# A change to a kernel

A Trainium2 kernel in Tile for eight cores. Each change is traced through the code before it is run; then its result is given, and at the end why.

## The inputs

From the reference program:

~~~python
kernel_name = 'mk_recurrent_d1_jaxref_r8_b58ba0'
_drawn_inputs = setup_float32
def setup_float32(seed: int=0):
    np.random.seed(seed)
    _w = jnp.asarray
    def _L0_attn_setup():
        import jax, jax.numpy as jnp
        import numpy as np
        EMBED_DIM = 256
        NUM_HEADS = 32
        HEAD_DIM = EMBED_DIM // NUM_HEADS
        BATCH = 2
        SEQ_LEN = 256
        key = jax.random.key(0)
        ks = jax.random.split(key, 5)
        scale = 1.0 / np.sqrt(EMBED_DIM)
        x = jax.random.normal(ks[0], (BATCH, SEQ_LEN, EMBED_DIM), dtype=jnp.float32)
        Wq = jax.random.normal(ks[1], (EMBED_DIM, EMBED_DIM), dtype=jnp.float32) * scale
        Wk = jax.random.normal(ks[2], (EMBED_DIM, EMBED_DIM), dtype=jnp.float32) * scale
        Wv = jax.random.normal(ks[3], (EMBED_DIM, EMBED_DIM), dtype=jnp.float32) * scale
        Wo = jax.random.normal(ks[4], (EMBED_DIM, EMBED_DIM), dtype=jnp.float32) * scale
        return {'x': x, 'Wq': Wq, 'Wk': Wk, 'Wv': Wv, 'Wo': Wo}
    _L0_attn_in = _L0_attn_setup()
    def _L0_ffn_setup():
        import jax, jax.numpy as jnp
        import numpy as np
        N_GROUP = 8
        TOPK_GROUP = 3
        TOP_K = 6
        ROUTED_SCALE = 1.0
        key = jax.random.key(0)
        ks = jax.random.split(key, 8)
        B, S, H, I, E = (2, 256, 256, 128, 32)
        SI = 2 * I
        s = 0.02
        return {'hidden_states': jax.random.normal(ks[0], (B, S, H), jnp.float32), 'gate_weight': jax.random.normal(ks[1], (E, H), jnp.float32) * s, 'w1': jax.random.normal(ks[2], (E, I, H), jnp.float32) * s, 'w2': jax.random.normal(ks[3], (E, H, I), jnp.float32) * s, 'w3': jax.random.normal(ks[4], (E, I, H), jnp.float32) * s, 'sw1': jax.random.normal(ks[5], (SI, H), jnp.float32) * s, 'sw2': jax.random.normal(ks[6], (H, SI), jnp.float32) * s, 'sw3': jax.random.normal(ks[7], (SI, H), jnp.float32) * s}
    _L0_ffn_in = _L0_ffn_setup()
    _d = {'L0_attn_x': _L0_attn_in['x'], 'L0_attn_Wq': _L0_attn_in['Wq'], 'L0_attn_Wk': _L0_attn_in['Wk'], 'L0_attn_Wv': _L0_attn_in['Wv'], 'L0_attn_Wo': _L0_attn_in['Wo'], 'L0_ffn_gate_weight': _L0_ffn_in['gate_weight'], 'L0_ffn_w1': _L0_ffn_in['w1'], 'L0_ffn_w2': _L0_ffn_in['w2'], 'L0_ffn_w3': _L0_ffn_in['w3'], 'L0_ffn_sw1': _L0_ffn_in['sw1'], 'L0_ffn_sw2': _L0_ffn_in['sw2'], 'L0_ffn_sw3': _L0_ffn_in['sw3']}
    _x0 = _d['L0_attn_x']
    _d['L0_attn_x'] = jax.random.normal(jax.random.fold_in(jax.random.key(0), 1), (8, 512, 256), dtype=_x0.dtype)
    del _x0
    return _d
def setup_float32(seed=0):
    import zlib
    import numpy as np
    out = dict(_drawn_inputs(seed))
    spreads = {}
    factors = {'L0_attn_Wq': 7.196,
     'L0_attn_Wk': 7.267,
     'L0_attn_Wv': 7.167,
     'L0_attn_Wo': 7.189,
     'L0_ffn_gate_weight': 8.0,
     'L0_ffn_w1': 8.0,
     'L0_ffn_w2': 8.0,
     'L0_ffn_w3': 8.0,
     'L0_ffn_sw1': 7.606,
     'L0_ffn_sw2': 7.551,
     'L0_ffn_sw3': 7.53}
    for name, (base, spread) in spreads.items():
        noise = np.random.default_rng([zlib.crc32(name.encode()), seed]).standard_normal(out[name].shape)
        drawn = base * np.exp(spread * noise) if base else spread * noise
        out[name] = jnp.asarray(drawn.astype(out[name].dtype))
    for name, factor in factors.items():
        out[name] = (out[name] * factor).astype(out[name].dtype)
    return out
def setup_inputs():
    return {k: jnp.asarray(v).astype(jnp.bfloat16) for k, v in setup_float32(0).items()}
~~~

## The kernel

This version passes the check below.

~~~python
import numpy as np
import concourse.bass as bass
import concourse.tile as tile
from concourse import mybir
from concourse.masks import make_identity
BF = mybir.dt.bfloat16
F32 = mybir.dt.float32
F32R = mybir.dt.float32r
ALU = mybir.AluOpType
ACT = mybir.ActivationFunctionType
X = mybir.AxisListType.X
GROUPS = [list(range(8))]
ALL = ("core_a", "core_b", "hbm")
def input_shard_spec():
    return {
        "L0_attn_x": (ALL, None, None),
        "L0_ffn_w1": (ALL, None, None),
        "L0_ffn_w2": (ALL, None, None),
        "L0_ffn_w3": (ALL, None, None),
        "L0_ffn_sw1": (ALL, None),
        "L0_ffn_sw2": (ALL, None),
        "L0_ffn_sw3": (ALL, None),
        "L0_attn_Wv": (ALL, None),
    }
ENG = mybir.EngineType
NTANH = 3
def kernel(tc: tile.TileContext, ins: dict, outs: list) -> None:
    nc = tc.nc
    with tc.manual_schedule(engines={ENG.PE, ENG.Activation, ENG.DVE, ENG.Pool, ENG.SP}):
        _body(tc, nc, ins, outs[0])
def _body(tc, nc, ins, out):
    from contextlib import ExitStack
    x_d = ins["L0_attn_x"]
    act = nc.scalar.activation
    ISC = float(1.0 / np.sqrt(8.0))
    V, P_, T = nc.vector, nc.gpsimd, nc.tensor
    with ExitStack() as st:
        sb = st.enter_context(tc.sbuf_pool(name="sb", bufs=1))
        wk = st.enter_context(tc.sbuf_pool(name="wk", bufs=3))
        dr = st.enter_context(tc.tile_pool(name="dr", bufs=1, space=bass.MemoryType.DRAM))
        ps_m = st.enter_context(tc.psum_pool(name="ps_m", bufs=2))
        ps_h = st.enter_context(tc.psum_pool(name="ps_h", bufs=2))
        ps_y = st.enter_context(tc.psum_pool(name="ps_y", bufs=2))
        def S(name, shape, dt=BF):
            return sb.tile(shape, dt, name=name)
        gw = S("gw", [32, 256])
        xb = S("xb", [128, 4, 256])
        w1n = S("w1n", [128, 4, 256])
        w3n = S("w3n", [128, 4, 256])
        w2n = S("w2n", [128, 4, 2, 128])
        wq, wkk, wo = [S(n, [128, 2, 256]) for n in ("wq", "wkk", "wo")]
        sw1, sw3, sw2, wv = [S(n, [32, 256]) for n in ("sw1", "sw3", "sw2", "wv")]
        ones = S("ones", [128, 128])
        ident = S("ident", [128, 128])
        identr = S("identr", [128, 128], F32R)
        zer = S("zer", [128, 256])
        scr = S("scr", [128, 1], F32)
        epst = S("epst", [128, 1], F32)
        wsend = S("wsend", [128, 4, 768])
        wa0 = S("wa0", [128, 8, 512])
        wb0 = S("wb0", [128, 8, 256])
        wall = [None] + [S(f"wall{c}", [128, 8, 768]) for c in range(1, 4)]
        ssend = S("ssend", [128, 8, 32])
        sall = S("sall", [128, 8, 8, 32])
        shT = S("shT", [128, 8, 256])
        cebc = S("cebc", [128, 32, 512])
        s_sb = S("s_sb", [128, 4, 256])
        pieces = [(0, 2), (2, 1), (3, 1)]
        osb = [S(f"osb{i}", [128, n, 256]) for i, (j0, n) in enumerate(pieces)]
        oall = [S(f"oall{i}", [128, 8, n, 256]) for i, (j0, n) in enumerate(pieces)]
        ld = nc.sync.dma_start
        nc.scalar.dma_start(out=gw[:], in_=ins["L0_ffn_gate_weight"][:, :])
        ld(out=xb[:], in_=x_d[0, :, :].rearrange("(p j) e -> p j e", j=4))
        w1v = ins["L0_ffn_w1"].rearrange("e i h -> i e h")
        w3v = ins["L0_ffn_w3"].rearrange("e i h -> i e h")
        w2v = ins["L0_ffn_w2"].rearrange("e (k p) i -> p e k i", p=128)
        def ldw(ld, a, b):
            ld(out=w1n[:, a:b], in_=w1v[:, a:b])
            ld(out=w3n[:, a:b], in_=w3v[:, a:b])
            for e in range(a, b):
                ld(out=w2n[:, e], in_=w2v[:, e])
        def ldk(t, key):
            ld(out=t[:], in_=ins[key].rearrange("(k p) f -> p k f", p=128))
        ldw(ld, 0, 1)
        ldk(wkk, "L0_attn_Wk")
        ldk(wq, "L0_attn_Wq")
        ldw(ld, 1, 2)
        for t, key in ((sw1, "L0_ffn_sw1"), (sw3, "L0_ffn_sw3"), (sw2, "L0_ffn_sw2"), (wv, "L0_attn_Wv")):
            ld(out=t[:], in_=ins[key][:, :])
        ldw(ld, 2, 4)
        ldk(wo, "L0_attn_Wo")
        cc = st.enter_context(tc.collective(
            replica_groups=GROUPS, shared_outs=[w[:] for w in [wa0, wb0, sall] + wall[1:] + oall], sems=10))
        V.memset(zer[:], 0.0)
        V.memset(scr[:], 1.0)
        V.memset(ones[:], 1.0)
        V.memset(epst[:], 1e-5)
        act(out=scr[:], in_=scr[:], func=ACT.Sqrt)
        make_identity(nc, ident[:])
        P_.tensor_copy(out=identr[:], in_=ident[:])
        wps = ps_m.tile([128, 256], F32, name="wps", tag="m")
        def warm(n, wps):
            for _ in range(n):
                T.matmul(wps[:], zer[:, 0:128], zer[:], start=True, stop=True)
        warm(10, wps)
        rr = [0]
        def hp(shape, dt, name):
            rr[0] += 1
            k = rr[0] % 3
            if k == 0:
                return ps_m.tile(shape, dt, name=name, tag="m")
            return ps_h.tile(shape, dt, name=name, tag=("h1", "h3")[k - 1])
        def cp(eng, o, i):
            if eng is nc.scalar:
                eng.copy(out=o, in_=i)
            else:
                eng.tensor_copy(out=o, in_=i)
        def transposes(blocks, dst, eng, name, alloc=None):
            n = len(blocks)
            w = blocks[0].shape[0]
            p = (alloc or hp)([128, n, w], BF, name)
            for q, b in enumerate(blocks):
                T.transpose(p[:, q, :], b, ident[:w, :w])
            cp(eng, dst, p[:])
        def mp(shape, dt, name):
            return ps_m.tile(shape, dt, name=name, tag="m")
        def yp(shape, dt, name):
            return ps_y.tile(shape, dt, name=name, tag="y")
        gT = S("gT", [128, 2, 32])
        xrT = S("xrT", [128, 2, 512])
        for k in range(2):
            transposes([xb[:, j, k * 128 : (k + 1) * 128] for j in range(4)],
                       xrT[:, k, :].rearrange("p (j t) -> p j t", j=4), nc.scalar, f"xrp{k}")
            if k == 0:
                transposes([gw[:, q * 128 : (q + 1) * 128] for q in range(2)], gT[:], nc.scalar, "gTp")
        st6 = S("st6", [128, 4, 6], F32)
        mv = S("mv", [128, 4, 2], F32)
        for j in range(4):
            V.bn_stats(out=st6[:, j, :], in_=xb[:, j, :])
        for j in range(4):
            V.bn_aggr(out=mv[:, j, :], in_=st6[:, j, :])
        rstd = S("rstd", [128, 4], F32)
        std = S("std", [128, 4], F32)
        act(out=std[:], in_=mv[:, :, 1], func=ACT.Sqrt, bias=epst[:])
        def wblocks(c):
            b = [w1n[:, c, k * 128 : (k + 1) * 128] for k in range(2)]
            b += [w3n[:, c, k * 128 : (k + 1) * 128] for k in range(2)]
            return b + [w2n[:, c, k, :] for k in range(2)]
        def weights(c, eng, alloc=None):
            transposes(wblocks(c), wsend[:, c, :].rearrange("p (q i) -> p q i", q=6), eng, f"wp{c}", alloc)
        winc = [None] * 6
        def wsendout(c):
            dst, src = {0: (wa0, wsend[:, 0, 0:512]), 4: (wb0, wsend[:, 0, 512:768]),
                        5: (sall, ssend[:].rearrange("p q i -> p (q i)"))}.get(c) or (wall[c], wsend[:, c, :])
            d = dst[:].rearrange("p r q i -> p r (q i)") if c == 5 else dst[:]
            winc[c] = cc.remote_dma_broadcast_einops(d, src, remote_sem=cc.sems[c], repeat="R p f -> S p R f")
        def wwait(c):
            dst = {0: wa0, 4: wb0, 5: sall}.get(c) or wall[c]
            cc.wait_inc(cc.sems[c], winc[c], acquire=[dst[:]])
            if c == 5:
                P_.tensor_copy(out=shT[:].rearrange("p q (r i) -> p q r i", r=8),
                               in_=sall[:].rearrange("p r q i -> p q r i"))
        xc = S("xc", [128, 3, 256], F32)
        P_.tensor_tensor(out=xc[:], in0=xb[:, 1:4, :], in1=mv[:, 1:4, 0:1].to_broadcast([128, 3, 256]),
                         op=ALU.subtract)
        b0 = wblocks(0)
        transposes(b0[:4], wsend[:, 0, 0:512].rearrange("p (q i) -> p q i", q=4), nc.vector, "wp0a")
        transposes(b0[4:], wsend[:, 0, 512:768].rearrange("p (q i) -> p q i", q=2), nc.scalar, "wp0b")
        act(out=scr[:], in_=scr[:], func=ACT.Exp)
        wsendout(0)
        wsendout(4)
        lg_ps = hp([128, 5, 32], F32, "lg_ps")
        for k in range(2):
            T.matmul(lg_ps[:, 4, :], ones[:], gT[:, k, :], start=(k == 0), stop=(k == 1))
        for j in range(4):
            for k in range(2):
                T.matmul(lg_ps[:, j, :], xrT[:, k, j * 128 : (j + 1) * 128], gT[:, k, :],
                         start=(k == 0), stop=(k == 1))
        w1_ps = yp([128, 6, 128], BF, "w1_ps")
        for q, b in enumerate(wblocks(1)):
            T.transpose(w1_ps[:, q, :], b, ident[:])
        wps2 = yp([128, 256], F32, "wps2")
        warm(18, wps2)
        V.reciprocal(out=rstd[:], in_=std[:])
        nmr = S("nmr", [128, 4], F32)
        V.scalar_tensor_tensor(out=nmr[:], in0=mv[:, :, 0], scalar=-1.0, in1=rstd[:], op0=ALU.mult, op1=ALU.mult)
        mg = S("mg", [128, 4, 32], F32)
        V.tensor_tensor(out=mg[:], in0=lg_ps[:, 4:5, :].to_broadcast([128, 4, 32]),
                        in1=mv[:, :, 0:1].to_broadcast([128, 4, 32]), op=ALU.mult)
        xnr = S("xnr", [128, 4, 256], F32R)
        xnT = S("xnT", [128, 2, 512])
        P_.tensor_tensor(out=xnr[:, 1:4, :], in0=xc[:], in1=rstd[:, 1:4].unsqueeze(2).to_broadcast([128, 3, 256]),
                         op=ALU.mult)
        wq32 = S("wq32", [128, 2, 256], F32R)
        wk32 = S("wk32", [128, 2, 256], F32R)
        P_.tensor_copy(out=wk32[:], in_=wkk[:])
        P_.tensor_copy(out=wq32[:], in_=wq[:])
        L = S("L", [128, 4, 32], F32)
        V.tensor_tensor(out=L[:], in0=lg_ps[:, 0:4, :], in1=mg[:], op=ALU.subtract)
        gm = S("gm", [128, 4, 8], F32)
        V.tensor_reduce(out=gm[:].rearrange("p j g -> p (j g)"),
                        in_=L[:].rearrange("p j (g q) -> p (j g) q", q=4), axis=X, op=ALU.max)
        g8 = S("g8", [128, 4, 8], F32)
        for j in range(4):
            V.max(out=g8[:, j, :], in_=gm[:, j, :])
        ex = S("ex", [128, 4, 32], F32)
        nb = S("nb", [128, 4], F32)
        V.scalar_tensor_tensor(out=nb[:], in0=g8[:, :, 0], scalar=-1.0, in1=rstd[:], op0=ALU.mult, op1=ALU.mult)
        zz = S("zz", [128, 4], F32)
        def xnr_act(j):
            act(out=xnr[:, j, :], in_=xb[:, j, :], func=ACT.Identity, bias=nmr[:, j : j + 1], scale=rstd[:, j : j + 1])
        xnr_act(0)
        for j in range(4):
            act(out=ex[:, j, :], in_=L[:, j, :], func=ACT.Exp, bias=nb[:, j : j + 1], scale=rstd[:, j : j + 1],
                accum_out=zz[:, j : j + 1])
        ind = S("ind", [128, 4, 8], F32)
        V.tensor_tensor(out=ind[:], in0=gm[:], in1=g8[:, :, 2:3].to_broadcast([128, 4, 8]), op=ALU.is_lt)
        ml = S("ml", [128, 4, 32], F32)
        V.scalar_tensor_tensor(
            out=ml[:].rearrange("p j (g q) -> p (j g) q", q=4),
            in0=ind[:].rearrange("p j g -> p (j g)").unsqueeze(2).to_broadcast([128, 32, 4]),
            scalar=-1e30, in1=L[:].rearrange("p j (g q) -> p (j g) q", q=4), op0=ALU.mult, op1=ALU.add)
        m8 = S("m8", [128, 4, 8], F32)
        for j in range(4):
            V.max(out=m8[:, j, :], in_=ml[:, j, :])
        sel = S("sel", [128, 4, 32], F32)
        V.tensor_tensor(out=sel[:], in0=ml[:], in1=m8[:, :, 5:6].to_broadcast([128, 4, 32]), op=ALU.is_ge)
        for k in range(2):
            xp = hp([128, 4, 128], F32R, f"xnp{k}")
            for j in range(4):
                T.transpose(xp[:, j, :], xnr[:, j, k * 128 : (k + 1) * 128], identr[:])
            cp((nc.vector, nc.scalar)[k], xnT[:, k, :].rearrange("p (j t) -> p j t", j=4), xp[:])
        V.tensor_tensor(out=sel[:], in0=sel[:], in1=ex[:], op=ALU.mult)
        ss = S("ss", [128, 4], F32)
        V.tensor_reduce(out=ss[:], in_=sel[:], axis=X, op=ALU.add)
        den = S("den", [128, 4], F32)
        V.scalar_tensor_tensor(out=den[:], in0=zz[:], scalar=1e-20, in1=ss[:], op0=ALU.mult, op1=ALU.add)
        V.reciprocal(out=den[:], in_=den[:])
        comb = S("comb", [128, 4, 32])
        V.tensor_tensor(out=comb[:].rearrange("p j (c r) -> p j r c", r=8),
                        in0=sel[:].rearrange("p j (r c) -> p j r c", c=4),
                        in1=den[:].unsqueeze(2).unsqueeze(3).to_broadcast([128, 4, 8, 4]), op=ALU.mult)
        cp(nc.vector, wsend[:, 1, :].rearrange("p (q i) -> p q i", q=6), w1_ps[:])
        wsendout(1)
        G = S("G", [128, 2, 256], F32R)
        G_ps = yp([128, 2, 256], F32, "G_ps")
        for eb in range(2):
            for j in range(4):
                T.matmul(G_ps[:, eb, :], xnr[:, j, eb * 128 : (eb + 1) * 128], xnr[:, j, :],
                         start=(j == 0), stop=(j == 3))
        M = S("M", [128, 2, 256], F32R)
        A = S("A", [128, 2, 256])
        smax = S("smax", [128, 2], F32)
        zrow = S("zrow", [128, 2], F32)
        cT = S("cT", [32, 4, 128])
        ce_d = dr.tile([32, 512], BF, name="ce_d")
        def e_ce():
            cT_ps = mp([32, 4, 128], BF, "cT_ps")
            for j in range(4):
                T.transpose(cT_ps[:, j, :], comb[:, j, :], ident[:])
            V.tensor_copy(out=cT[:], in_=cT_ps[:])
            ld(out=ce_d[:], in_=cT[:].rearrange("e j t -> e (j t)"))
            for lo, hi in ((8, 12), (12, 20)):
                ld(out=cebc[:, lo:hi, 0:256], in_=ce_d[lo:hi, 0:256].partition_broadcast(128))
        def e_ce0b():
            nc.gpsimd.dma_start(out=cebc[:, 20:32, 0:256], in_=ce_d[20:32, 0:256].partition_broadcast(128))
        def e_ce1():
            for lo in (0, 16):
                nc.gpsimd.dma_start(out=cebc[:, lo : lo + 16, 256:512],
                                    in_=ce_d[lo : lo + 16, 256:512].partition_broadcast(128))
        att = {}
        def e_M():
            M_ps = yp([128, 2, 256], F32, "M_ps")
            for eb in range(2):
                for k in range(2):
                    T.matmul(M_ps[:, eb, :], G[:, k, eb * 128 : (eb + 1) * 128], wk32[:, k, :],
                             start=(k == 0), stop=(k == 1))
            cp(nc.scalar, M[:], M_ps[:])
        def e_S():
            S_ps = yp([128, 2, 256], F32, "S_ps")
            for eb in range(2):
                for k in range(2):
                    T.matmul(S_ps[:, eb, :], wq32[:, k, eb * 128 : (eb + 1) * 128], M[:, k, :],
                             start=(k == 0), stop=(k == 1))
            V.tensor_reduce(out=smax[:], in_=S_ps[:], axis=X, op=ALU.max)
            V.tensor_scalar(out=smax[:], in0=smax[:], scalar1=-ISC, scalar2=None, op0=ALU.mult)
            att["S"] = S_ps
        def e_exp():
            S_ps = att["S"]
            for eb in range(2):
                act(out=A[:, eb, :], in_=S_ps[:, eb, :], func=ACT.Exp, bias=smax[:, eb : eb + 1], scale=ISC,
                    accum_out=zrow[:, eb : eb + 1])
        def e_shared():
            s_ps = mp([128, 8, 32], BF, "ssp")
            for q in range(8):
                src = (sw1, sw3, sw2, wv)[q // 2]
                T.transpose(s_ps[:, q, :], src[:, (q % 2) * 128 : (q % 2 + 1) * 128], ident[:32, :32])
            cp(nc.scalar, ssend[:], s_ps[:])
            wsendout(5)
        def ce_pe(step):
            n = 2 * step
            cps = mp([128, 2, 256], F32, "cps")
            for q in range(2):
                for j in range(2):
                    T.matmul(cps[:, q, j * 128 : (j + 1) * 128],
                             comb[:, j, n + q : n + q + 1].to_broadcast([128, 128]), ident[:], start=True, stop=True)
            act(out=cebc[:, n : n + 2, 0:256], in_=cps[:], func=ACT.Copy, scale=0.5 if step < NTANH else 1.0)
        SH = -1
        def units(piece, step):
            if step == SH:
                return [([shT[:, k, q * 128 : (q + 1) * 128] for k in range(2)],
                         [shT[:, 2 + k, q * 128 : (q + 1) * 128] for k in range(2)],
                         shT[:, 4 + q, :]) for q in range(2)], None
            per = 2 if pieces[piece][1] == 2 else 4
            n0 = step * per
            r = []
            for n in range(n0, n0 + per):
                w = wall[n // 8][:, n % 8, :] if n >= 8 else wa0[:, n, :]
                r.append(([w[:, k * 128 : (k + 1) * 128] for k in range(2)],
                          [w[:, 256 + k * 128 : 256 + (k + 1) * 128] for k in range(2)],
                          w[:, 512:768] if n >= 8 else wb0[:, n, :]))
            return r, n0
        def front(piece, step):
            j0, nt = pieces[piece]
            t0, nk = j0 * 128, nt * 128
            us, n0 = units(piece, step)
            nu = len(us)
            h1 = ps_h.tile([128, nu, nk], F32, name="h1", tag="h1")
            h3 = ps_h.tile([128, nu, nk], F32, name="h3", tag="h3")
            for q, (a, b, _) in enumerate(us):
                for k in range(2):
                    T.matmul(h1[:, q, :], a[k], xnT[:, k, t0 : t0 + nk], start=(k == 0), stop=(k == 1))
            for q, (a, b, _) in enumerate(us):
                for k in range(2):
                    T.matmul(h3[:, q, :], b[k], xnT[:, k, t0 : t0 + nk], start=(k == 0), stop=(k == 1))
            g = wk.tile([128, nu, nk], BF, name="g", tag="g")
            h = wk.tile([128, nu, nk], BF, name="h", tag="h")
            tanh = piece == 0 and 0 <= step < NTANH
            if tanh:
                th = wk.tile([128, nu, nk], F32, name="th", tag="th")
                act(out=th[:], in_=h1[:], func=ACT.Tanh, scale=0.5)
            else:
                act(out=g[:], in_=h1[:], func=ACT.Silu)
            for f in mid.get((piece, step), []):
                f()
            if n0 is None:
                V.tensor_tensor(out=h[:], in0=h3[:], in1=g[:], op=ALU.mult)
            else:
                u = wk.tile([128, nu, nk], BF, name="u", tag="u")
                V.tensor_tensor(out=u[:], in0=h3[:], in1=cebc[:, n0 : n0 + nu, t0 : t0 + nk], op=ALU.mult)
                if tanh:
                    V.scalar_tensor_tensor(out=g[:], in0=th[:], scalar=1.0, in1=h1[:], op0=ALU.add, op1=ALU.mult)
                V.tensor_tensor(out=h[:], in0=u[:], in1=g[:], op=ALU.mult)
            return h
        ys = [None] * 3
        A0 = list(range(16))
        orders = [A0[:13] + [SH] + A0[13:], [0, 1, 2, SH, 3, 4, 5, 6, 7], [0, 1, 2, 3, 4, 5, 6, 7, SH]]
        oinc = [None] * 3
        def back(piece, step, h):
            us, _ = units(piece, step)
            nt = pieces[piece][1]
            first, lst = step == orders[piece][0], step == orders[piece][-1]
            if first:
                ys[piece] = ps_y.tile([128, nt, 256], F32, name="y", tag="y")
            for q in range(len(us)):
                for jj in range(nt):
                    T.matmul(ys[piece][:, jj, :], h[:, q, jj * 128 : (jj + 1) * 128], us[q][2],
                             start=(first and q == 0 and jj == 0),
                             stop=(lst and q == len(us) - 1), skip_group_check=True)
        parts = [[(0, 128)], [(0, 128)], [(0, 64), (64, 128)]]
        osem = [6, 7, 8]
        def finish(piece):
            j0, nt = pieces[piece]
            gl = wk.tile([128, nt, 256], BF, name="gl", tag="gl")
            act(out=gl[:], in_=ys[piece][:], func=ACT.Silu)
            z = wk.tile([128, nt, 256], BF, name="z", tag="z")
            V.tensor_tensor(out=z[:], in0=gl[:], in1=s_sb[:, j0 : j0 + nt, :], op=ALU.mult)
            V.tensor_tensor(out=osb[piece][:], in0=z[:], in1=xb[:, j0 : j0 + nt, :], op=ALU.add)
            oinc[piece] = []
            for i, (a, b) in enumerate(parts[piece]):
                oinc[piece].append(cc.remote_dma_broadcast_einops(
                    oall[piece][a:b], osb[piece][a:b], remote_sem=cc.sems[osem[piece] + i],
                    repeat="R p a f -> S p R a f"))
        wos = S("wos", [128, 2, 256])
        P = S("P", [128, 2, 256])
        Rt = S("Rt", [128, 2, 256])
        def e_wos():
            V.reciprocal(out=zrow[:], in_=zrow[:])
            for eb in range(2):
                V.tensor_scalar(out=wos[:, eb, :], in0=wo[:, eb, :], scalar1=zrow[:, eb : eb + 1],
                                scalar2=None, op0=ALU.mult)
        def e_P():
            P_ps = mp([128, 2, 256], F32, "P_ps")
            for fb in range(2):
                for k in range(2):
                    T.matmul(P_ps[:, fb, :], A[:, k, fb * 128 : (fb + 1) * 128], wos[:, k, :],
                             start=(k == 0), stop=(k == 1))
            cp(nc.scalar, P[:], P_ps[:])
        def e_R():
            R_ps = mp([128, 2, 256], F32, "R_ps")
            for eb in range(2):
                for k in range(2):
                    T.matmul(R_ps[:, eb, :], shT[:, 6 + k, eb * 128 : (eb + 1) * 128], P[:, k, :], start=(k == 0), stop=(k == 1))
            cp(nc.scalar, Rt[:], R_ps[:])
        def e_s(jp):
            s_ps = mp([128, 2, 256], F32, "s_ps")
            for jj in range(2):
                for k in range(2):
                    j = jp * 2 + jj
                    T.matmul(s_ps[:, jj, :], xnT[:, k, j * 128 : (j + 1) * 128], Rt[:, k, :],
                             start=(k == 0), stop=(k == 1))
            cp(nc.scalar, s_sb[:, jp * 2 : jp * 2 + 2, :], s_ps[:])
        cp(nc.scalar, G[:], G_ps[:])
        wwait(0)
        wwait(4)
        mid = {(0, 0): [lambda: ce_pe(0)]}
        hooks = {
            0: [e_ce, e_M, e_shared, lambda: ce_pe(1)],
            1: [e_S, lambda: ce_pe(2)],
            2: [e_exp, lambda: ce_pe(3), lambda: wwait(1)],
            3: [lambda: weights(2, nc.scalar, mp), lambda: wsendout(2), e_ce0b, e_wos],
            4: [lambda: weights(3, nc.scalar, mp), lambda: wsendout(3)],
            5: [e_ce1, lambda: wwait(2)],
            6: [e_P],
            8: [lambda: wwait(3), lambda: wwait(5)],
            13: [e_R],
            14: [lambda: e_s(0)],
            15: [lambda: e_s(1)],
        }
        pend, done = [], []
        def pop():
            piece, step, h = pend.pop(0)
            back(piece, step, h)
            if step == orders[piece][-1]:
                done.append(piece)
        for piece in range(3):
            for step in orders[piece]:
                h = front(piece, step)
                if done:
                    finish(done.pop())
                pend.append((piece, step, h))
                keep = 2 if (piece, step) == (2, 6) else 1
                while len(pend) > keep:
                    pop()
                if piece == 0:
                    for f in hooks.get(step, []):
                        f()
        while pend:
            pop()
        finish(done.pop())
        ov = out.rearrange("r (p j) e -> p r j e", j=4)
        for i, (j0, nt) in enumerate(pieces):
            for q, (a, b) in enumerate(parts[i]):
                cc.wait_inc(cc.sems[osem[i] + q], oinc[i][q], acquire=[oall[i][a:b]])
                ld(out=ov[a:b, :, j0 : j0 + nt, :], in_=oall[i][a:b])
~~~

## The check

Each version is built for the chip and then run in the instruction-level simulator with its race detector on. The run must end, and the outputs must be finite and agree with the reference within bounds. A version can fail by a data race, a semaphore race, a deadlock, NaN or inf, wrong values, a read of memory that it has not written, or a refusal by the build. The simulator fills memory that was never written with NaN and refuses most reads of bytes that still belong to an earlier tile. Tile gives a tile its slot at its first write; tiles of one tag take their slots in the order in which the code first writes them, while other ready work may be reordered; a deadlock over slots is found when the kernel is built.

## Change 1, to the kernel above

~~~diff
--- before.py
+++ after.py
@@ -291,7 +291,7 @@
                 act(out=A[:, eb, :], in_=S_ps[:, eb, :], func=ACT.Exp, bias=smax[:, eb : eb + 1], scale=ISC,
                     accum_out=zrow[:, eb : eb + 1])
         def e_shared():
-            s_ps = mp([128, 8, 32], BF, "ssp")
+            s_ps = yp([128, 8, 32], BF, "ssp")
             for q in range(8):
                 src = (sw1, sw3, sw2, wv)[q // 2]
                 T.transpose(s_ps[:, q, :], src[:, (q % 2) * 128 : (q % 2 + 1) * 128], ident[:32, :32])
@@ -374,8 +374,9 @@
             gl = wk.tile([128, nt, 256], BF, name="gl", tag="gl")
             act(out=gl[:], in_=ys[piece][:], func=ACT.Silu)
             z = wk.tile([128, nt, 256], BF, name="z", tag="z")
-            V.tensor_tensor(out=z[:], in0=gl[:], in1=s_sb[:, j0 : j0 + nt, :], op=ALU.mult)
-            V.tensor_tensor(out=osb[piece][:], in0=z[:], in1=xb[:, j0 : j0 + nt, :], op=ALU.add)
+            eng = V if piece == 2 else P_
+            eng.tensor_tensor(out=z[:], in0=gl[:], in1=s_sb[:, j0 : j0 + nt, :], op=ALU.mult)
+            eng.tensor_tensor(out=osb[piece][:], in0=z[:], in1=xb[:, j0 : j0 + nt, :], op=ALU.add)
             oinc[piece] = []
             for i, (a, b) in enumerate(parts[piece]):
                 oinc[piece].append(cc.remote_dma_broadcast_einops(
@@ -415,14 +416,14 @@
         wwait(4)
         mid = {(0, 0): [lambda: ce_pe(0)]}
         hooks = {
-            0: [e_ce, e_M, e_shared, lambda: ce_pe(1)],
-            1: [e_S, lambda: ce_pe(2)],
+            0: [e_ce, e_M, lambda: ce_pe(1)],
+            1: [e_shared, e_S, lambda: ce_pe(2)],
             2: [e_exp, lambda: ce_pe(3), lambda: wwait(1)],
             3: [lambda: weights(2, nc.scalar, mp), lambda: wsendout(2), e_ce0b, e_wos],
-            4: [lambda: weights(3, nc.scalar, mp), lambda: wsendout(3)],
-            5: [e_ce1, lambda: wwait(2)],
-            6: [e_P],
-            8: [lambda: wwait(3), lambda: wwait(5)],
+            5: [e_P],
+            6: [lambda: weights(3, nc.scalar, mp), lambda: wsendout(3)],
+            7: [e_ce1, lambda: wwait(2)],
+            8: [lambda: wwait(5), lambda: wwait(3)],
             13: [e_R],
             14: [lambda: e_s(0)],
             15: [lambda: e_s(1)],
@@ -439,7 +440,7 @@
                 if done:
                     finish(done.pop())
                 pend.append((piece, step, h))
-                keep = 2 if (piece, step) == (2, 6) else 1
+                keep = 2 if (piece, step) == (2, 6) or (piece < 2 and step == SH) else 1
                 while len(pend) > keep:
                     pop()
                 if piece == 0:
~~~

### Trace

1. Hunks in order.
 - `e_shared`: the PSUM tile `s_ps` (512 B per partition) moves from tag "m" to tag "y", two bufs.
 - `finish`: for pieces 0 and 1 the two `tensor_tensor` ops producing `z` and `osb` move from Vector to Pool.
 - `hooks`: `e_shared` moves from step 0 to step 1, ahead of `e_S`; `e_P` from 6 to 5; `weights(3)` and send 3 from 4 to 6; `e_ce1` and wait 2 from 5 to 7; at 8, waits 5 and 3 swap.
 - `keep`: also 2 at the SH step of pieces 0 and 1, touching tag "h" and the order of `back`.

2. First writes on tag "y". Setup writes `w1_ps`, `wps2`, `G_ps`. Hook 0 writes `M_ps`. Step 1 runs `front(0,1)`; `pend` is then two long, so `back(0,0)` first-writes `ys[0]`. Hook 1 then writes `s_ps`, then `S_ps`. Later come `ys[1]` and `ys[2]`. `ys[0]` lives until `finish(0)` reads it, after `front(1,1)`.

3. Can `s_ps` get a bank? When `ys[0]` is written, `G_ps` has its scalar copy `cp(nc.scalar, G[:], G_ps[:])` queued before the loop, and `M_ps` has `cp(nc.scalar, M[:], M_ps[:])` in hook 0. Both copies need only PE work already earlier on PE. So `ys[0]` takes one bank and `s_ps` takes the other.

4. Can `S_ps` get a bank while `ys[0]` holds one? The other bank holds `s_ps`, whose only reader is `cp(nc.scalar, ssend[:], s_ps[:])`. On Scalar that copy follows the Tanh of step 1, which needs h1 of `front(0,1)`, already earlier on PE. It therefore completes without needing `S_ps`. The bank is free again and `S_ps` may take it, if slots are drawn from whatever is free. Tile allocates slots from a free pool, or emits a wait for a release. Strict rotation would instead hand `S_ps` the bank of `ys[0]`, whose release stands behind `S_ps` on PE, and that would be a cycle. The free-pool description excludes this, but it is the place of greatest exposure.

5. The remaining "y" tiles. `S_ps` ends with `e_exp` at hook 2. `ys[1]` is first written by `back(1,0)`, run after `front(1,1)` and `finish(0)`. `ys[2]` follows `finish(1)` in the same way (`front(2,1)`, `finish(1)`, `back(2,0)`). At most two tiles are live. Eight banks stay in use: 2 for "m", 4 for h1/h3, 2 for "y".

6. Do written bits suffer? The transposes into `s_ps` do not accumulate. `S_ps` starts each eb group with `start=(k == 0)` and finishes it before the next group opens. `ys[0]` is in a different bank, and a first_mm matmul clears only its own bank, as the Trainium skill's PSUM page states. The running sum survives.

7. Tag "m" now runs cps0, cT, cps1, cps2, cps3, wp2, P, wp3, R, then the two `s_ps`. Each has one prompt copy on Scalar or Vector. `e_P` at hook 5 reads `A` (`e_exp`, hook 2) and `wos` (`e_wos`, hook 3), both written earlier under those names. `e_R` at 13 reads `P` from hook 5 and `shT` from wait 5 at hook 8.

8. Weight arrival. Piece 0 uses n = 2·step and 2·step+1, so `wall[1]` serves steps 4–7, `wall[2]` 8–11, `wall[3]` 12–15. Wait 1 is in hook 2. Wait 2 is in hook 7, which runs after `front(0,7)` and before `front(0,8)`. Wait 3 is in hook 8, before step 12. `shT` is copied at hook 8 and first read by SH, after step 12. All reads follow their waits.

9. Sends and waits across cores. Sends are issued 0, 4, 1, 5, 2, 3, the same sequence as before. Waits run 0, 4, 1, 2, 5, 3. Send 2 (hook 3) precedes wait 2 (hook 7); send 3 (hook 6) precedes wait 3; send 5 (hook 1) precedes wait 5. Before send 3 stand only waits 0, 4 and 1, whose sends are issued unconditionally before them. No core can hold another in a ring. `winc[c]` is set before every `wwait(c)`, and each semaphore has a single stream, so the swap at hook 8 mixes no increments.

10. `cebc`. `e_ce1` fills columns 256:512, first read by `front(1,0)` with t0 = 256. Hook 7 is long before that. Steps 0–3 read the `ce_pe` columns, steps 4–9 the `ld` ranges 8:20, and steps 10–15 the range 20:32 from `e_ce0b` in hook 3. None of those writers moved past its reader.

11. Is Pool legal in `finish`? `gl`, `s_sb`, `z`, `xb` and `osb` are all SBUF; only the Scalar Silu reads `ys` in PSUM. For piece 0, shapes are [128, 2, 256] on every operand. `z` is produced and consumed on Pool: core k handles partitions 16k to 16k+15 in both instructions, so no core reads another core's share, which is the hazard the Trainium skill's GPSIMD page warns of. The send of `osb` follows through the tracked dependency. `s_sb` 0:2 and 2:4 are written at hooks 14 and 15, before `finish(0)`. bf16 rounding of `z` and `osb` is in the same places.

12. Could Pool stall there? Pool work ahead of `finish(0)` is the waits and `shT` copy of hooks up to 8, already satisfiable by step 9. The output waits are written after `finish(2)`.

13. `keep`. At (0, SH) `pend` is [12, SH] and nothing pops. `front(0,13)` makes three, then both pop in order. Live `h` tiles are 12, SH and 13, exactly `bufs=3`; h(11) was consumed at step 12. `g`, `u` and h1/h3 are consumed inside `front`, so they do not lengthen. Piece 1 does the same with 2, SH, 3. `first` and `lst` name steps 0 and 15 (or 7 for piece 1), so start and stop flags land where they did.

14. Weighing. No read precedes its writer, no semaphore is shared, and no operand is illegal. The riskiest access is `S_ps` taking a "y" slot while `ys[0]` is live; `cp(nc.scalar, ssend[:], s_ps[:])` frees the other bank before it. A pass is the forecast, with a slot deadlock at build as the only serious alternative.

Verdict before the run: it passes the check (chance of passing: 77 in 100).

### Result

The version passed the check.

## Why change 1 passed

A near version deadlocked:

~~~text
concourse.bass_interp.DeadlockException: Deadlock detected!
Tile ssp_434 (needed by I-435, InstMatmult from kernel.py::297) is waiting for a slot of tag 'y' of pool 'ps_y' (bufs=2); all of that tag's slots are held by S_ps_427, y_422.
If the tiles on a line above must be live at the same time, raise bufs= for their tag or give some of them another tag.
Core 0, ins I-436, InstMatmult from kernel.py::297 deadlocked waiting for instruction I-435, InstMatmult from kernel.py::297 to start in instruction I-436
Core 0, ins I-437, InstMatmult from kernel.py::297 deadlocked waiting for instruction I-436, InstMatmult from kernel.py::297 to start in instruction I-437
[cut]
~~~

From that version to this one:

~~~diff
--- before.py
+++ after.py
@@ -418,5 +418,5 @@
         hooks = {
             0: [e_ce, e_M, lambda: ce_pe(1)],
-            1: [e_S, e_shared, lambda: ce_pe(2)],
+            1: [e_shared, e_S, lambda: ce_pe(2)],
             2: [e_exp, lambda: ce_pe(3), lambda: wwait(1)],
             3: [lambda: weights(2, nc.scalar, mp), lambda: wsendout(2), e_ce0b, e_wos],
~~~

The weak place is tag "y" with two bufs. `ys[0]` is first written by `back(0,0)`, before hook 1, and is held until `finish(0)`, so `s_ps` and `S_ps` must share the other slot one after the other.

The hook line `1: [e_shared, e_S, lambda: ce_pe(2)],` keeps this right. `s_ps` has one reader, `cp(nc.scalar, ssend[:], s_ps[:])`, which follows at once inside `e_shared`, so the slot is free again when `e_S` first writes `S_ps`. `S_ps` then keeps it until the Exp of `e_exp` in hook 2, and the first write of the next "y" tile, `ys[1]`, stands behind `finish(0)` in the written order.

The near version had `e_S, e_shared`. There `S_ps` took the slot first, and its last reader, `e_exp`, stands in hook 2, behind `e_shared` in the written order. The message says this: ssp waits for tag 'y' while "all of that tag's slots are held by S_ps_427, y_422". The transposes of `s_ps` wait for a release that later instructions of the manual schedule must give; the links after PE are likely, since the message is cut. The message and the code give the rule: when all of a tag's slots are held, at least one of them must have a release that does not need the instruction that waits for a slot, and that does not stand on its engine, in the manual schedule, behind work that does.

On a chip. No chip run of this version is shown, and a pass in the simulator leaves that open.

The trace in hindsight. The forecast was right. Steps 3 and 4 decided it: the copy to `ssend` frees one slot while `ys[0]` holds the other. The doubt in step 4 about strict rotation is settled by the pass, since `S_ps` had to take a slot while `ys[0]` was live.

Step 12 is false in part: "Pool work ahead of `finish(0)` is the waits and `shT` copy". `wwait` calls `cc.wait_inc`, which by default executes nothing and holds no engine; the `shT` copy waits because it reads `sall`. Pool also carries the DMA issues of `e_ce0b` and `e_ce1`. The conclusion stands.

Step 13's three live `h` tiles and step 5's eight banks recount correctly. Step 4's free-pool reading rested on Tile's description, not on a printed line.

To carry over. When a short-lived PSUM tile moves to a two-buf tag that a long-lived accumulator already holds, check that each other tile's last reader is issued before the next tile's first write, and that hook order keeps it so.
